# A change to a kernel

A Trainium2 kernel in Tile for eight cores. Each change is traced through the code before it is run; then its result is given, and at the end why.

## The inputs

From the reference program:

~~~python
kernel_name = 'mk_flamingo_gated_d1_seqx_r4_7cbdac'
~~~

The reference program's inputs, by name, type and shape, before any split over the cores:

~~~text
x: bfloat16 [4, 512, 256]
ctx_512: bfloat16 [4, 512, 128]
g_xattn: bfloat16 [1]
g_ffn: bfloat16 [1]
L0_xattn_Wk: bfloat16 [256, 256]
L0_xattn_bk: bfloat16 [256]
L0_xattn_Wq: bfloat16 [256, 256]
L0_xattn_bq: bfloat16 [256]
L0_xattn_Wv: bfloat16 [256, 256]
L0_xattn_bv: bfloat16 [256]
L0_xattn_Wck: bfloat16 [128, 256]
L0_xattn_bck: bfloat16 [256]
L0_xattn_Wcq: bfloat16 [256, 256]
L0_xattn_bcq: bfloat16 [256]
L0_xattn_Wcv: bfloat16 [128, 256]
L0_xattn_bcv: bfloat16 [256]
L0_xattn_Wp: bfloat16 [256, 256]
L0_xattn_bp: bfloat16 [256]
L0_ffn_router_w: bfloat16 [8, 256]
L0_ffn_w1: bfloat16 [8, 256, 512]
L0_ffn_w2: bfloat16 [8, 512, 256]
~~~

## The kernel

This version passes the check below. Lines that stand in the diff are not repeated here, as marked.

~~~python
import numpy as np
import concourse.bass as bass
import concourse.tile as tile
from concourse import mybir
from concourse.kernels.custom_comms.mesh import tile_mesh_allgather_device
F32 = mybir.dt.float32
BF16 = mybir.dt.bfloat16
U32 = mybir.dt.uint32
ACTF = mybir.ActivationFunctionType
ALU = mybir.AluOpType
GROUPS = [list(range(8))]
def input_shard_spec():
    b = ("core_a", "core_b")
    return {"x": (b, None, None), "ctx_512": (b, None, None)}
def _consts():
    m = np.zeros((2, 128, 64), np.float32)
    for p in range(2):
        k = np.arange(128)[:, None]
        i = np.arange(64)[None, :]
        m[p] = (k <= 2 * i + p).astype(np.float32)
    m = np.concatenate([m, m], axis=2)
    ev = np.zeros((128, 2), np.float32)
    r = np.arange(128)
# ... lines 24 to 40 stand in the diff
    from contextlib import ExitStack
# ... lines 42 to 252 stand in the diff
        st2 = T([128, 2, 6], F32, "st2")
        mv2 = T([128, 2, 2], F32, "mv2")
# ... lines 255 to 351 stand in the diff
~~~

## The check

Each version is built for the chip and then run in the instruction-level simulator with its race detector on. The run must end, and the outputs must be finite and agree with the reference within bounds. A version can fail by a data race, a semaphore race, a deadlock, NaN or inf, wrong values, a read of memory that it has not written, or a refusal by the build. The simulator fills memory that was never written with NaN and refuses most reads of bytes that still belong to an earlier tile. Tile gives a tile its slot at its first write; tiles of one tag take their slots in the order in which the code first writes them, while other ready work may be reordered; a deadlock over slots is found when the kernel is built.

## Change 1, to the kernel above

~~~diff
--- before.py
+++ after.py
@@ -24,17 +24,16 @@
     ev[:, 0] = ((r // 16) % 2 == 0)
     ev[:, 1] = ((r // 16) % 2 == 1)
     io = np.tile(np.arange(8, dtype=np.float32)[None], (128, 1))
-    misc = np.concatenate([ev, io], axis=1)
-    return m, misc, np.eye(128, dtype=np.float32)
+    misc = np.concatenate([ev, io, np.eye(128, dtype=np.float32)], axis=1)
+    return m, misc
 def kernel(tc, ins, outs):
     nc = tc.nc
     out = outs[0]
     pid = nc.partition_id()
     par = pid % 2
-    mask_np, misc_np, eye_np = _consts()
+    mask_np, misc_np = _consts()
     mask_d = nc.inline_tensor(mask_np)
     misc_d = nc.inline_tensor(misc_np)
-    eye_d = nc.inline_tensor(eye_np)
     x, ctx = ins["x"], ins["ctx_512"]
     W = {k[len("L0_xattn_"):]: v for k, v in ins.items() if k.startswith("L0_xattn_")}
     rw, w1, w2 = ins["L0_ffn_router_w"], ins["L0_ffn_w1"], ins["L0_ffn_w2"]
@@ -42,211 +41,195 @@
     with ExitStack() as es:
         cst = es.enter_context(tc.tile_pool(name="cst", bufs=1))
         wk = es.enter_context(tc.tile_pool(name="wk", bufs=2))
-        psS = es.enter_context(tc.tile_pool(name="psS", bufs=2, space=bass.MemoryType.PSUM))
-        psA = es.enter_context(tc.tile_pool(name="psA", bufs=2, space=bass.MemoryType.PSUM))
-        psM = es.enter_context(tc.tile_pool(name="psM", bufs=2, space=bass.MemoryType.PSUM))
+        psS = es.enter_context(tc.tile_pool(name="psS", bufs=3, space=bass.MemoryType.PSUM))
+        psA = es.enter_context(tc.tile_pool(name="psA", bufs=1, space=bass.MemoryType.PSUM))
+        psM = es.enter_context(tc.tile_pool(name="psM", bufs=1, space=bass.MemoryType.PSUM))
         def T(shape, dt, name):
             return cst.tile(shape, dt, name=name)
+        def WT(shape, dt, tag, bufs=2):
+            return wk.tile(shape, dt, tag=tag, name=tag, bufs=bufs)
+        def PS():
+            return psS.tile([128, 2, 512], F32, tag="s", name="s")
+        def PM(shape, dt):
+            return psM.tile(shape, dt, tag="m", name="m")
+        def PA():
+            return psA.tile([128, 512], F32, tag="a", name="a")
         xs = T([128, 4, 256], BF16, "xs")
         xv = x[0].rearrange("(t p) c -> p t c", p=128)
+        misc = T([128, 138], F32, "misc")
+        cs = T([128, 4, 128], BF16, "cs")
         nc.sync.dma_start(xs[:, 0:2, :], xv[:, 0:2, :])
-        nc.scalar.dma_start(xs[:, 2:4, :], xv[:, 2:4, :])
-        cs = T([128, 4, 128], BF16, "cs")
+        nc.scalar.dma_start(misc[:], misc_d[:, :])
         nc.sync.dma_start(cs[:], ctx[0].rearrange("(t p) c -> p t c", p=128))
-        eyef = T([128, 128], F32, "eyef")
-        nc.scalar.dma_start(eyef[:], eye_d[:, :])
-        misc = T([128, 10], F32, "misc")
-        nc.gpsimd.dma_start(misc[:], misc_d[:, :])
-        wt = {}
+        eyef = misc[:, 10:138]
+        wt, bt = {}, {}
         def loadw(n, eng):
             kk = W[n].shape[0] // 128
             t = T([128, kk, 256], BF16, "w_" + n)
             eng.dma_start(t[:], W[n].rearrange("(k p) o -> p k o", p=128))
             wt[n] = t
-        loadw("Wck", nc.sync)
+        def loadb(n, eng):
+            t = T([128, 2], BF16, "b_" + n)
+            eng.dma_start(t[:], W[n].rearrange("(c p) -> p c", p=128))
+            bt[n] = t
+        neghalf = T([128, 4], F32, "neghalf")
+        nc.gpsimd.memset(neghalf[:], -0.5)
+        loadb("bcq", nc.gpsimd)
+        loadb("bck", nc.gpsimd)
+        loadw("Wck", nc.scalar)
         loadw("Wcq", nc.scalar)
+        nc.sync.dma_start(xs[:, 2:4, :], xv[:, 2:4, :])
         loadw("Wcv", nc.sync)
-        loadw("Wk", nc.scalar)
+        loadw("Wk", nc.sync)
         loadw("Wq", nc.sync)
         loadw("Wv", nc.sync)
         loadw("Wp", nc.sync)
-        bt = {}
-        for n in ("bcq", "bck", "bq", "bk", "bv", "bcv"):
-            t = T([128, 2], BF16, "b_" + n)
-            nc.gpsimd.dma_start(t[:], W[n].rearrange("(c p) -> p c", p=128))
-            bt[n] = t
-        mask = T([128, 1, 128], BF16, "mask")
-        nc.gpsimd.dma_start(mask[:], mask_d[bass.ds(par, 1), :, :].rearrange("o p f -> p o f"))
-        gx = T([128, 2], BF16, "gx")
-        nc.gpsimd.dma_start(gx[:, 0:1], ins["g_xattn"][None, :].broadcast_to([128, 1]))
-        nc.gpsimd.dma_start(gx[:, 1:2], ins["g_ffn"][None, :].broadcast_to([128, 1]))
-        bpb = T([128, 256], BF16, "bpb")
-        nc.gpsimd.dma_start(bpb[:], W["bp"][None, :].broadcast_to([128, 256]))
-        rws = T([8, 256], BF16, "rws")
-        nc.gpsimd.dma_start(rws[:], rw[:, :])
         xq = T([128, 2, 256], BF16, "xq")
         xqv = x[0].rearrange("(t i two) c -> i t two c", t=2, two=2)
-        nc.gpsimd.dma_start(xq[:], xqv[:, :, bass.ds(par, 1), :].rearrange("i t o c -> i t (o c)"))
         w1s, w2s = [], []
         for e in range(8):
             a = T([128, 2, 512], BF16, f"w1_{e}")
             nc.sync.dma_start(a[:], w1[e].rearrange("(k p) f -> p k f", p=128))
+            w1s.append(a)
+        for e in range(8):
             b = T([128, 4, 256], BF16, f"w2_{e}")
             nc.sync.dma_start(b[:], w2[e].rearrange("(k p) f -> p k f", p=128))
-            w1s.append(a)
             w2s.append(b)
         eyeb = T([128, 128], BF16, "eyeb")
-        nc.vector.tensor_copy(eyeb[:], eyef[:])
-        neghalf = T([128, 4], F32, "neghalf")
-        nc.gpsimd.memset(neghalf[:], -0.5)
-        tg = T([128, 2], F32, "tg")
-        nc.scalar.activation(tg[:], gx[:], ACTF.Tanh)
-        va = {}
-        for n in ("v", "cv"):
-            va[n] = T([128, 4, 16, 17], BF16, "va_" + n)
-            nc.gpsimd.memset(va[n][:, :, :, 16:17], 1.0)
-        ps0 = [T([128, 4, 256], BF16, f"p0_{i}") for i in range(2)]
-        ps1 = [T([128, 2, 512], BF16, f"p1_{i}") for i in range(2)]
-        for t in ps0 + ps1:
-            nc.gpsimd.memset(t[:, :, 0:64], 0.0)
-        pcs = [T([128, 2, 512], BF16, f"pc_{i}") for i in range(2)]
-        bvs = T([128, 2], F32, "bvs")
-        nc.gpsimd.tensor_tensor(bvs[:], bt["bv"][:], bt["bcv"][:], ALU.add)
+        nc.vector.tensor_copy(eyeb[:], eyef)
         st = T([128, 4, 6], F32, "st")
         mv = T([128, 4, 2], F32, "mv")
         rs = T([128, 4], F32, "rs")
         rst = T([128, 4], F32, "rst")
         xn = T([128, 4, 256], BF16, "xn")
         xnT = T([128, 2, 512], BF16, "xnT")
-        for h in range(2):
+        def ln1_stats(h):
             for t in (2 * h, 2 * h + 1):
                 nc.vector.bn_stats(st[:, t, :], xs[:, t, :])
                 nc.vector.bn_aggr(mv[:, t, :], st[:, t, :])
             sl = slice(2 * h, 2 * h + 2)
             nc.vector.tensor_scalar(rs[:, sl], mv[:, sl, 1], 1e-5, None, ALU.add)
             nc.gpsimd.tensor_tensor(rst[:, sl], rs[:, sl], neghalf[:, sl], ALU.pow)
+        def ln1_apply(h):
             for t in (2 * h, 2 * h + 1):
                 nc.vector.tensor_scalar(xn[:, t, :], xs[:, t, :], mv[:, t, 0:1], rst[:, t:t + 1],
                                         ALU.subtract, ALU.mult)
-            pt = psM.tile([128, 2, 256], BF16, tag="m")
+        def ln1_T(h, pt):
             for k in range(2):
                 for t in range(2):
                     nc.tensor.transpose(pt[:, k, t * 128:(t + 1) * 128],
                                         xn[:, 2 * h + t, k * 128:(k + 1) * 128], eyeb[:])
-            nc.vector.tensor_copy(xnT[:, :, h * 256:(h + 1) * 256], pt[:])
-        cT = T([128, 512], BF16, "cT")
-        pt = psA.tile([128, 512], BF16, tag="a")
-        for t in range(4):
-            nc.tensor.transpose(pt[:, t * 128:(t + 1) * 128], cs[:, t, :], eyeb[:])
-        nc.scalar.copy(cT[:], pt[:])
+            nc.vector.tensor_copy(xnT[:, :, h * 256:(h + 1) * 256], pt)
         xnq = xnT.rearrange("c k (i two) -> c k i two", two=2)
-        def proj_k(n, src, kk, bias, dst):
-            for c in range(2):
-                pk = psS.tile([128, 1024], F32, tag="s")
-                for k in range(kk):
-                    rhs = src[:, k, :] if kk == 2 else src[:, :]
-                    nc.tensor.matmul(pk[:, 0:512], lhsT=wt[n][:, k, c * 128:(c + 1) * 128], rhs=rhs,
-                                     start=(k == 0), stop=(k == kk - 1))
-                nc.scalar.activation(dst[:, c, :], pk[:, 0:512], ACTF.Identity, bias=bias[:, c:c + 1])
-        def proj_q(n, bias, dst):
-            for c in range(2):
-                pq = psM.tile([128, 256], F32, tag="m")
-                for k in range(2):
-                    nc.tensor.matmul(pq[:], lhsT=wt[n][:, k, c * 128:(c + 1) * 128],
-                                     rhs=xnq[:, k, :, bass.ds(par, 1)],
-                                     start=(k == 0), stop=(k == 1))
-                for eo in range(2):
-                    nc.vector.tensor_scalar(dst[:, c, eo, :], pq[:], bias[:, c:c + 1],
-                                            misc[:, eo:eo + 1], ALU.add, ALU.mult)
-        def proj_v(n, src, kk, dst):
-            for t in range(4):
-                pv = psM.tile([128, 256], F32, tag="m")
-                for k in range(kk):
-                    lhs = src[:, k, t * 128:(t + 1) * 128] if kk == 2 else src[:, t * 128:(t + 1) * 128]
-                    nc.tensor.matmul(pv[:], lhsT=lhs, rhs=wt[n][:, k, :], start=(k == 0), stop=(k == kk - 1))
-                nc.vector.tensor_copy(dst[:, t, :, 0:16], pv.rearrange("p (h d) -> p h d", d=16))
-        bf = {}
-        for n in ("bcq", "bck", "bq", "bk"):
-            bf[n] = T([128, 2], F32, "bf_" + n)
-            nc.vector.tensor_copy(bf[n][:], bt[n][:])
         kcT = T([128, 2, 512], BF16, "kcT")
         kT = T([128, 2, 512], BF16, "kT")
         qcm = T([128, 2, 2, 256], BF16, "qcm")
         qm = T([128, 2, 2, 256], BF16, "qm")
-        proj_k("Wck", cT, 1, bf["bck"], kcT)
-        proj_q("Wcq", bf["bcq"], qcm)
-        proj_v("Wcv", cT, 1, va["cv"])
-        proj_k("Wk", xnT, 2, bf["bk"], kT)
-        proj_q("Wq", bf["bq"], qm)
-        proj_v("Wv", xnT, 2, va["v"])
-        xres = T([128, 2, 256], F32, "xres")
-        bps = T([128, 256], F32, "bps")
-        nc.vector.tensor_scalar(bps[:], bpb[:], tg[:, 0:1], None, ALU.mult)
-        for t in range(2):
-            nc.vector.tensor_tensor(xres[:, t, :], xq[:, t, :], bps[:], ALU.add)
-        rwT = T([128, 2, 8], F32, "rwT")
-        prw = psA.tile([128, 2, 8], BF16, tag="a")
-        for k in range(2):
-            nc.tensor.transpose(prw[:, k, :], rws[:, k * 128:(k + 1) * 128], eyeb[0:8, 0:8])
-        nc.vector.tensor_copy(rwT[:], prw[:])
-        cnt = {"n": 0}
-        def S_mm(out_ap, ksrc, qsrc, h, blk, q0, qn):
-            c, hh = divmod(h, 8)
-            s, eo = divmod(hh, 2)
-            nc.tensor.matmul(out_ap, lhsT=ksrc[32 * s:32 * s + 32, c, blk * 128:(blk + 1) * 128],
-                             rhs=qsrc[32 * s:32 * s + 32, c, eo, q0:q0 + qn], start=True, stop=True)
-        def PV_mm(acc, h, P_ap, vsrc, blk, first, last):
-            nc.tensor.matmul(acc[:, h * 17:h * 17 + 17], lhsT=P_ap, rhs=vsrc[:, blk, h, :],
-                             start=first, stop=last)
-        def cross_unit(t, u, acc):
+        va = {}
+        def proj_k(n, src, kk, bias, dst, c, pk, ev):
+            for k in range(kk):
+                rhs = src[:, k, :] if kk == 2 else src[:, :]
+                nc.tensor.matmul(pk, lhsT=wt[n][:, k, c * 128:(c + 1) * 128], rhs=rhs,
+                                 start=(k == 0), stop=(k == kk - 1))
+            if ev == "a":
+                nc.scalar.activation(dst[:, c, :], pk, ACTF.Identity, bias=bias[:, c:c + 1])
+            else:
+                nc.vector.tensor_scalar(dst[:, c, :], pk, bias[:, c:c + 1], None, ALU.add)
+        def proj_q(n, bias, dst, c, q0, qn, pq):
+            for k in range(2):
+                nc.tensor.matmul(pq, lhsT=wt[n][:, k, c * 128:(c + 1) * 128],
+                                 rhs=xnq[:, k, q0:q0 + qn, bass.ds(par, 1)],
+                                 start=(k == 0), stop=(k == 1))
+            for eo in range(2):
+                nc.vector.tensor_scalar(dst[:, c, eo, q0:q0 + qn], pq, bias[:, c:c + 1],
+                                        misc[:, eo:eo + 1], ALU.add, ALU.mult)
+        def proj_v(n, src, kk, dst, t, pv):
+            for k in range(kk):
+                lhs = src[:, k, t * 128:(t + 1) * 128] if kk == 2 else src[:, t * 128:(t + 1) * 128]
+                nc.tensor.matmul(pv, lhsT=lhs, rhs=wt[n][:, k, :], start=(k == 0), stop=(k == kk - 1))
+            nc.vector.tensor_copy(dst[:, t, :, 0:16], pv.rearrange("p (h d) -> p h d", d=16))
+        bf = {}
+        for n in ("bcq", "bck", "bq", "bk"):
+            bf[n] = T([128, 2], F32, "bf_" + n)
+        cT = T([128, 512], BF16, "cT")
+        ps0 = [T([128, 4, 256], BF16, f"p0_{i}") for i in range(3)]
+        ps1 = [T([128, 2, 512], BF16, f"p1_{i}") for i in range(3)]
+        pcs = [T([128, 2, 512], BF16, f"pc_{i}") for i in range(3)]
+        mask = T([128, 1, 128], BF16, "mask")
+        class Unit:
+            pass
+        def heads2(u):
             c, i = divmod(u, 4)
-            ha = 8 * c + [0, 1, 4, 5][i]
-            hb = ha + 2
-            s = psS.tile([128, 2, 512], F32, tag="s")
-            for j in range(4):
-                for b, h in enumerate((ha, hb)):
-                    S_mm(s[:, b, j * 128:(j + 1) * 128], kcT, qcm, h, j, t * 128, 128)
-            P = pcs[u % 2]
-            nc.scalar.activation(P[:], s[:], ACTF.Exp, scale=0.25)
-            for b, h in enumerate((ha, hb)):
-                for j in range(4):
-                    PV_mm(acc, h, P[:, b, j * 128:(j + 1) * 128], va["cv"], j, j == 0, j == 3)
-        def self0_unit(u, acc):
-            c, i = divmod(u, 2)
-            heads = [8 * c + 4 * i + d for d in range(4)]
-            s = psS.tile([128, 2, 512], F32, tag="s")
+            ha = 8 * c + (0, 4, 1, 5)[i]
+            return ha, ha + 2
+        def mk(kind, t, u):
+            U = Unit()
+            U.kind, U.t, U.u = kind, t, u
+            if kind == "c":
+                U.heads = heads2(u)
+                U.ksrc, U.qsrc, U.v = kcT, qcm, "cv"
+                U.blocks = [(j, j * 128, t * 128, 128, j * 128) for j in range(4)]
+                U.P = pcs[u % 3]
+            elif t == 0:
+                U.heads = tuple(4 * u + d for d in range(4))
+                U.ksrc, U.qsrc, U.v = kT, qm, "v"
+                U.blocks = [(1, 0, 64, 64, 0), (0, 64, 0, 128, 128)]
+                U.P = ps0[u % 3]
+            else:
+                U.heads = heads2(u)
+                U.ksrc, U.qsrc, U.v = kT, qm, "v"
+                U.blocks = [(3, 0, 192, 64, 0), (2, 64, 128, 128, 128), (0, 192, 128, 128, 256),
+                            (1, 320, 128, 128, 384)]
+                U.P = ps1[u % 3]
+            return U
+        def S_ops(U):
+            U.s = PS()
+            nh = len(U.heads)
+            res = []
             for b in range(2):
-                for d in range(2):
-                    h = heads[2 * b + d]
-                    S_mm(s[:, b, d * 256:d * 256 + 64], kT, qm, h, 1, 64, 64)
-                    S_mm(s[:, b, d * 256 + 64:d * 256 + 192], kT, qm, h, 0, 0, 128)
-            P = ps0[u % 2]
-            nc.scalar.activation(P[:, :, 64:256],
-                                 s.rearrange("p b (d f) -> p (b d) f", f=256)[:, :, 0:192],
-                                 ACTF.Exp, scale=0.25)
-            nc.vector.tensor_tensor(P[:, :, 64:192], P[:, :, 64:192],
-                                    mask[:].broadcast_to([128, 4, 128]), ALU.mult)
-            for k, h in enumerate(heads):
-                PV_mm(acc, h, P[:, k, 0:128], va["v"], 1, True, False)
-                PV_mm(acc, h, P[:, k, 128:256], va["v"], 0, False, True)
-        def self1_unit(u, acc):
-            c, i = divmod(u, 4)
-            ha = 8 * c + [0, 1, 4, 5][i]
-            hb = ha + 2
-            s = psS.tile([128, 2, 512], F32, tag="s")
-            for j, (o, q0, qn) in ((3, (0, 192, 64)), (2, (64, 128, 128)), (0, (192, 128, 128)), (1, (320, 128, 128))):
-                for b, h in enumerate((ha, hb)):
-                    S_mm(s[:, b, o:o + qn], kT, qm, h, j, q0, qn)
-            P = ps1[u % 2]
-            nc.scalar.activation(P[:, :, 64:512], s[:, :, 0:448], ACTF.Exp, scale=0.25)
-            nc.vector.tensor_tensor(P[:, :, 64:192], P[:, :, 64:192],
-                                    mask[:].broadcast_to([128, 2, 128]), ALU.mult)
-            for b, h in enumerate((ha, hb)):
-                for n, j in enumerate((3, 2, 0, 1)):
-                    PV_mm(acc, h, P[:, b, n * 128:(n + 1) * 128], va["v"], j, n == 0, n == 3)
+                ops = []
+                hs = U.heads[b:b + 1] if nh == 2 else U.heads[2 * b:2 * b + 2]
+                for d, h in enumerate(hs):
+                    c, hh = divmod(h, 8)
+                    s, eo = divmod(hh, 2)
+                    for (j, o, q0, qn, _) in U.blocks:
+                        base = o + d * 256
+                        ops.append((U.s[:, b, base:base + qn],
+                                    U.ksrc[32 * s:32 * s + 32, c, j * 128:(j + 1) * 128],
+                                    U.qsrc[32 * s:32 * s + 32, c, eo, q0:q0 + qn]))
+                res.append(ops)
+            return res
+        def S_emit(us):
+            lists = []
+            for U in us:
+                lists += S_ops(U)
+            n = max(len(l) for l in lists)
+            for i in range(n):
+                for l in lists:
+                    if i < len(l):
+                        nc.tensor.matmul(l[i][0], lhsT=l[i][1], rhs=l[i][2], start=True, stop=True)
+        def E_emit(U):
+            if U.kind == "c":
+                nc.scalar.activation(U.P[:], U.s[:], ACTF.Exp, scale=0.25)
+            elif U.t == 0:
+                nc.scalar.activation(U.P[:, :, 64:256],
+                                     U.s.rearrange("p b (d f) -> p (b d) f", f=256)[:, :, 0:192],
+                                     ACTF.Exp, scale=0.25)
+                nc.vector.tensor_tensor(U.P[:, :, 64:192], U.P[:, :, 64:192],
+                                        mask[:].broadcast_to([128, 4, 128]), ALU.mult)
+            else:
+                nc.scalar.activation(U.P[:, :, 64:512], U.s[:, :, 0:448], ACTF.Exp, scale=0.25)
+                nc.vector.tensor_tensor(U.P[:, :, 64:192], U.P[:, :, 64:192],
+                                        mask[:].broadcast_to([128, 2, 128]), ALU.mult)
+        def PV_emit(U, acc):
+            for d, h in enumerate(U.heads):
+                n = len(U.blocks)
+                for i, (j, _, _, _, po) in enumerate(U.blocks):
+                    nc.tensor.matmul(acc[:, h * 17:h * 17 + 17], lhsT=U.P[:, d, po:po + 128],
+                                     rhs=va[U.v][:, j, h, :], start=(i == 0), stop=(i == n - 1))
         def norm(acc, dst):
             av = acc[:, 0:272].rearrange("p (h d) -> p h d", d=17)
-            r = wk.tile([128, 16, 1], F32, tag="rden")
+            r = WT([128, 16, 1], F32, "rden")
             nc.vector.reciprocal(r[:], av[:, :, 16:17])
             nc.vector.tensor_tensor(dst.rearrange("p (h d) -> p h d", d=16), av[:, :, 0:16],
                                     r[:].broadcast_to([128, 16, 16]), ALU.mult)
@@ -255,97 +238,260 @@
         x1 = T([128, 2, 256], F32, "x1")
         gates = T([128, 2, 8], F32, "gates")
         x2T = T([128, 2, 2, 128], BF16, "x2T")
-        def attn(t):
-            accc = psA.tile([128, 512], F32, tag="a")
-            yc = wk.tile([128, 256], BF16, tag="yc")
-            for u in range(8):
-                cross_unit(t, u, accc)
-            norm(accc, yc[:])
-            accs = psA.tile([128, 512], F32, tag="a")
-            if t == 0:
-                for u in range(4):
-                    self0_unit(u, accs)
-            else:
-                for u in range(8):
-                    self1_unit(u, accs)
-            ysf = wk.tile([128, 256], BF16, tag="ysf")
-            norm(accs, ysf[:])
-            y = wk.tile([128, 256], BF16, tag="y")
-            nc.vector.tensor_tensor(y[:], ysf[:], yc[:], ALU.add)
-            return y
-        def mid(t, y):
-            py = psM.tile([128, 2, 128], BF16, tag="m")
-            yT = wk.tile([128, 2, 128], BF16, tag="yT")
-            for k in range(2):
-                nc.tensor.transpose(py[:, k, :], y[:, k * 128:(k + 1) * 128], eyeb[:])
-                nc.vector.tensor_scalar(yT[:, k, :], py[:, k, :], bvs[:, k:k + 1], None, ALU.add)
-            pa = psM.tile([128, 256], F32, tag="m")
+        ycT = T([128, 2, 2, 128], BF16, "ycT")
+        hpre = T([128, 8, 512], BF16, "hpre")
+        tg = T([128, 2], F32, "tg")
+        bvs = T([128, 2], F32, "bvs")
+        xres = T([128, 2, 256], F32, "xres")
+        rwT = T([128, 2, 8], F32, "rwT")
+        bpb = T([128, 256], BF16, "bpb")
+        gx = T([128, 2], BF16, "gx")
+        rws = T([8, 256], BF16, "rws")
+        def cross_end(t, acc):
+            yc = WT([128, 256], BF16, "yc")
+            norm(acc, yc[:])
+            return yc
+        def cross_T(t, yc):
+            py = PM([128, 2, 128], BF16)
+            for k in range(2):
+                nc.tensor.transpose(py[:, k, :], yc[:, k * 128:(k + 1) * 128], eyeb[:])
+            for k in range(2):
+                nc.vector.tensor_scalar(ycT[:, t, k, :], py[:, k, :], bvs[:, k:k + 1], None, ALU.add)
+        def mid(t, acc, fill=None):
+            ys = WT([128, 256], BF16, "ys")
+            norm(acc, ys[:])
+            if fill:
+                fill(0)
+            py = PM([128, 2, 128], BF16)
+            for k in range(2):
+                nc.tensor.transpose(py[:, k, :], ys[:, k * 128:(k + 1) * 128], eyeb[:])
+            yT = WT([128, 2, 128], BF16, "yT")
+            nc.vector.tensor_tensor(yT[:], py[:], ycT[:, t], ALU.add)
+            pa = PM([128, 256], F32)
             for k in range(2):
                 nc.tensor.matmul(pa[:], lhsT=yT[:, k, :], rhs=wt["Wp"][:, k, :], start=(k == 0), stop=(k == 1))
             nc.vector.scalar_tensor_tensor(x1[:, t, :], pa[:], tg[:, 0:1], xres[:, t, :], ALU.mult, ALU.add)
             nc.vector.bn_stats(st2[:, t, :], x1[:, t, :])
             nc.vector.bn_aggr(mv2[:, t, :], st2[:, t, :])
-            r0 = wk.tile([128, 2], F32, tag="r0")
+            r0 = WT([128, 2], F32, "r0")
             nc.vector.tensor_scalar(r0[:, 0:1], mv2[:, t, 1:2], 1e-5, None, ALU.add)
             nc.gpsimd.tensor_tensor(r0[:, 1:2], r0[:, 0:1], neghalf[:, 0:1], ALU.pow)
-            xn2 = wk.tile([128, 256], F32, tag="xn2")
+            xn2 = WT([128, 256], F32, "xn2")
             nc.vector.tensor_scalar(xn2[:], x1[:, t, :], mv2[:, t, 0:1], r0[:, 1:2], ALU.subtract, ALU.mult)
-            px = psM.tile([128, 2, 128], F32, tag="m")
-            for k in range(2):
-                nc.tensor.transpose(px[:, k, :], xn2[:, k * 128:(k + 1) * 128], eyef[:])
+            if fill:
+                fill(1)
+            px = PM([128, 2, 128], F32)
+            for k in range(2):
+                nc.tensor.transpose(px[:, k, :], xn2[:, k * 128:(k + 1) * 128], eyef)
             nc.vector.tensor_copy(x2T[:, t, :, :], px[:])
-            x2f = wk.tile([128, 2, 128], F32, tag="x2f")
+            x2f = WT([128, 2, 128], F32, "x2f")
             nc.vector.tensor_copy(x2f[:], px[:])
-            pl = psM.tile([128, 8], F32, tag="m")
+            return x2f
+        def router(t, x2f):
+            pl = PM([128, 8], F32)
             for k in range(2):
                 nc.tensor.matmul(pl[:], lhsT=x2f[:, k, :], rhs=rwT[:, k, :], start=(k == 0), stop=(k == 1))
-            lg = wk.tile([128, 8], F32, tag="lg")
+            lg = WT([128, 8], F32, "lg")
             nc.vector.tensor_copy(lg[:], pl[:])
-            mx = wk.tile([128, 8], F32, tag="mx")
-            ix = wk.tile([128, 8], U32, tag="ix")
+            mx = WT([128, 8], F32, "mx")
+            ix = WT([128, 8], U32, "ix")
             nc.vector.max_with_indices(mx[:], ix[:], lg[:])
-            ixf = wk.tile([128, 2], F32, tag="ixf")
+            ixf = WT([128, 2], F32, "ixf")
             nc.vector.tensor_copy(ixf[:], ix[:, 0:2])
-            d = wk.tile([128, 4], F32, tag="d")
+            d = WT([128, 4], F32, "d")
             nc.vector.tensor_tensor(d[:, 0:1], mx[:, 0:1], mx[:, 1:2], ALU.subtract)
             nc.scalar.activation(d[:, 1:2], d[:, 0:1], ACTF.Tanh, scale=0.5)
-            hg = wk.tile([128, 2], F32, tag="hg")
+            hg = WT([128, 2], F32, "hg")
             nc.vector.tensor_scalar(hg[:, 0:1], d[:, 1:2], 0.5, 0.5, ALU.mult, ALU.add)
             nc.vector.tensor_scalar(hg[:, 1:2], d[:, 1:2], -0.5, 0.5, ALU.mult, ALU.add)
             nc.vector.tensor_scalar(hg[:], hg[:], tg[:, 1:2], None, ALU.mult)
-            gb = wk.tile([128, 2, 8], F32, tag="gb")
+            gb = WT([128, 2, 8], F32, "gb")
             for s in range(2):
                 nc.vector.tensor_scalar(gb[:, s, :], misc[:, 2:10], ixf[:, s:s + 1], hg[:, s:s + 1],
                                         ALU.is_equal, ALU.mult)
             nc.vector.tensor_tensor(gates[:, t, :], gb[:, 0, :], gb[:, 1, :], ALU.add)
-        def moe(t):
-            yacc = x1[:, t, :]
-            o = T([128, 256], BF16, f"o{t}")
-            ya = [T([128, 256], F32, f"ya{t}_{i}") for i in range(2)]
-            for e in range(8):
-                ph = psS.tile([128, 1024], F32, tag="s")
-                for f in range(4):
-                    for k in range(2):
-                        nc.tensor.matmul(ph[:, f * 128:(f + 1) * 128],
-                                         lhsT=w1s[e][:, k, f * 128:(f + 1) * 128], rhs=x2T[:, t, k, :],
-                                         start=(k == 0), stop=(k == 1))
-                hT = wk.tile([128, 512], BF16, tag="hT", bufs=3)
-                nc.scalar.activation(hT[:], ph[:, 0:512], ACTF.Gelu)
-                po = psM.tile([128, 256], F32, tag="m")
-                for f in range(4):
-                    nc.tensor.matmul(po[:], lhsT=hT[:, f * 128:(f + 1) * 128], rhs=w2s[e][:, f, :],
-                                     start=(f == 0), stop=(f == 3))
-                dst = o[:] if e == 7 else ya[e % 2][:]
-                nc.vector.scalar_tensor_tensor(dst, po[:], gates[:, t, e:e + 1], yacc, ALU.mult, ALU.add)
-                yacc = dst
+        def w1_mm(t, e, ph):
+            for f in range(4):
+                for k in range(2):
+                    nc.tensor.matmul(ph[:, f * 128:(f + 1) * 128],
+                                     lhsT=w1s[e][:, k, f * 128:(f + 1) * 128], rhs=x2T[:, t, k, :],
+                                     start=(k == 0), stop=(k == 1))
+        def w2_mm(e, hT, po):
+            for f in range(4):
+                nc.tensor.matmul(po, lhsT=hT[:, f * 128:(f + 1) * 128], rhs=w2s[e][:, f, :],
+                                 start=(f == 0), stop=(f == 3))
+        o_t = [T([128, 256], BF16, f"o{t}") for t in range(2)]
+        ya = [[T([128, 256], F32, f"ya{t}_{i}") for i in range(2)] for t in range(2)]
+        yacc = [x1[:, 0, :], x1[:, 1, :]]
+        def comb(t, e, po):
+            dst = o_t[t][:] if e == 7 else ya[t][e % 2][:]
+            nc.vector.scalar_tensor_tensor(dst, po, gates[:, t, e:e + 1], yacc[t], ALU.mult, ALU.add)
+            yacc[t] = dst
+        def send(t):
             every = T([128, 8, 256], BF16, f"every{t}")
-            tile_mesh_allgather_device(tc, every[:], o[:], "R p f -> S p R f", replica_groups=GROUPS, stream=t)
+            tile_mesh_allgather_device(tc, every[:], o_t[t][:], "R p f -> S p R f", replica_groups=GROUPS, stream=t)
             ov = out.rearrange("b (t i p) c -> t i b (p c)", t=2, p=2)
             nc.sync.dma_start(ov[t], every.rearrange("i (b p) c -> i b (p c)", p=2))
-        with tc.manual_schedule(engines={mybir.EngineType.Activation}):
-            y0 = attn(0)
-            y1 = attn(1)
-            mid(0, y0)
-            mid(1, y1)
-            moe(0)
-            moe(1)
+        ET = mybir.EngineType
+        with tc.manual_schedule(engines={ET.Activation, ET.PE, ET.DVE, ET.Pool}):
+            nc.scalar.preload_act_table(ACTF.Exp)
+            ln1_stats(0)
+            pt = PM([128, 512], BF16)
+            for t in range(4):
+                nc.tensor.transpose(pt[:, t * 128:(t + 1) * 128], cs[:, t, :], eyeb[:])
+            nc.scalar.copy(cT[:], pt[:])
+            for n in ("bcq", "bck"):
+                nc.vector.tensor_copy(bf[n][:], bt[n][:])
+            ln1_apply(0)
+            loadb("bq", nc.gpsimd)
+            loadb("bk", nc.gpsimd)
+            nc.gpsimd.dma_start(gx[:, 0:1], ins["g_xattn"][None, :].broadcast_to([128, 1]))
+            pk = PS()
+            proj_k("Wck", cT, 1, bf["bck"], kcT, 0, pk[:, 0, :], "a")
+            ln1_T(0, PA().bitcast(BF16)[:, 0:512].rearrange("p (k f) -> p k f", k=2))
+            pq = PM([128, 128], F32)
+            proj_q("Wcq", bf["bcq"], qcm, 0, 0, 128, pq[:])
+            proj_k("Wck", cT, 1, bf["bck"], kcT, 1, pk[:, 1, :], "a")
+            units = ([mk("c", 0, u) for u in range(8)] + [mk("s", 0, u) for u in range(4)] +
+                     [mk("c", 1, u) for u in range(8)] + [mk("s", 1, u) for u in range(8)])
+            N = len(units)
+            S_emit(units[0:2])
+            E_emit(units[0])
+            pq = PM([128, 128], F32)
+            proj_q("Wcq", bf["bcq"], qcm, 1, 0, 128, pq[:])
+            ln1_stats(1)
+            nc.gpsimd.dma_start(gx[:, 1:2], ins["g_ffn"][None, :].broadcast_to([128, 1]))
+            va["v"] = T([128, 4, 16, 17], BF16, "va_v")
+            va["cv"] = T([128, 4, 16, 17], BF16, "va_cv")
+            nc.gpsimd.memset(va["cv"][:, :, :, 16:17], 1.0)
+            nc.gpsimd.memset(va["v"][:, :, :, 16:17], 1.0)
+            nc.gpsimd.dma_start(mask[:], mask_d[bass.ds(par, 1), :, :].rearrange("o p f -> p o f"))
+            for t_ in ps0 + ps1:
+                nc.gpsimd.memset(t_[:, :, 0:64], 0.0)
+            loadb("bv", nc.gpsimd)
+            loadb("bcv", nc.gpsimd)
+            nc.gpsimd.dma_start(bpb[:], W["bp"][None, :].broadcast_to([128, 256]))
+            nc.gpsimd.dma_start(xq[:], xqv[:, :, bass.ds(par, 1), :].rearrange("i t o c -> i t (o c)"))
+            nc.gpsimd.dma_start(rws[:], rw[:, :])
+            accs = {}
+            st_ = {}
+            def f_vc(t):
+                pv = PM([128, 256], F32)
+                proj_v("Wcv", cT, 1, va["cv"], t, pv[:])
+            def f_v(t):
+                pv = PM([128, 256], F32)
+                proj_v("Wv", xnT, 2, va["v"], t, pv[:])
+            def f_k(c):
+                pk = PM([128, 512], F32)
+                proj_k("Wk", xnT, 2, bf["bk"], kT, c, pk[:], "d")
+            def f_q(c):
+                pq = PM([128, 256], F32)
+                proj_q("Wq", bf["bq"], qm, c, 0, 256, pq[:])
+            def f_qc1(c):
+                pq = PM([128, 128], F32)
+                proj_q("Wcq", bf["bcq"], qcm, c, 128, 128, pq[:])
+            def f_x23():
+                ln1_apply(1)
+                ln1_T(1, PM([128, 2, 256], BF16))
+            def f_b():
+                for n in ("bq", "bk"):
+                    nc.vector.tensor_copy(bf[n][:], bt[n][:])
+            def f_res():
+                nc.scalar.activation(tg[:], gx[:], ACTF.Tanh)
+                nc.vector.tensor_tensor(bvs[:], bt["bv"][:], bt["bcv"][:], ALU.add)
+                bps = T([128, 256], F32, "bps")
+                nc.vector.tensor_scalar(bps[:], bpb[:], tg[:, 0:1], None, ALU.mult)
+                for t in range(2):
+                    nc.vector.tensor_tensor(xres[:, t, :], xq[:, t, :], bps[:], ALU.add)
+                prw = PM([128, 2, 8], BF16)
+                for k in range(2):
+                    nc.tensor.transpose(prw[:, k, :], rws[:, k * 128:(k + 1) * 128], eyeb[0:8, 0:8])
+                nc.vector.tensor_copy(rwT[:], prw[:])
+            def f_w1(e):
+                ph = PM([128, 512], F32)
+                w1_mm(0, e, ph)
+                nc.vector.tensor_copy(hpre[:, e, :], ph[:])
+            def f_mid0():
+                st_["x2f0"] = mid(0, accs["s0"])
+            def f_router0():
+                router(0, st_["x2f0"])
+            fills = {
+                0: [lambda: f_vc(0), lambda: f_vc(1), lambda: f_vc(2), lambda: f_vc(3)],
+                1: [f_x23], 2: [f_b, lambda: f_k(0)], 3: [lambda: f_q(0)],
+                4: [lambda: f_k(1)], 5: [lambda: f_q(1)],
+                6: [lambda: f_v(0), lambda: f_v(1)], 7: [lambda: f_v(2), lambda: f_v(3)],
+                8: [f_res, lambda: f_qc1(0)], 9: [lambda: f_qc1(1)],
+                10: [lambda: cross_T(0, st_["yc0"])],
+                12: [f_mid0], 13: [f_router0],
+                21: [lambda: cross_T(1, st_["yc1"])],
+            }
+            for e in range(8):
+                fills.setdefault(14 + e + (e > 5), []).append(lambda e=e: f_w1(e))
+            key = lambda U: U.kind + str(U.t)
+            last = {}
+            for i, U in enumerate(units):
+                last[key(U)] = i
+            def after_PV(i):
+                U = units[i]
+                if last[key(U)] == i:
+                    if U.kind == "c":
+                        st_["yc%d" % U.t] = cross_end(U.t, accs[key(U)])
+            def PV(i):
+                U = units[i]
+                if key(U) not in accs:
+                    accs[key(U)] = PA()
+                PV_emit(U, accs[key(U)])
+                after_PV(i)
+            for i in range(0, N, 2):
+                if i > 0:
+                    E_emit(units[i])
+                for f in fills.get(i, []):
+                    f()
+                if i > 0:
+                    PV(i - 1)
+                E_emit(units[i + 1])
+                if i + 2 < N:
+                    S_emit(units[i + 2:i + 4])
+                for f in fills.get(i + 1, []):
+                    f()
+                PV(i)
+            PV(N - 1)
+            hT0 = {}
+            def g0(e):
+                hT0[e] = WT([128, 512], BF16, "hT0", 8)
+                nc.scalar.activation(hT0[e][:], hpre[:, e, :], ACTF.Gelu)
+            for e in range(8):
+                g0(e)
+            def w2pair(t, e, hts):
+                po = PS()
+                for d in range(2):
+                    w2_mm(e + d, hts[e + d], po[:, d, 0:256])
+                for d in range(2):
+                    comb(t, e + d, po[:, d, 0:256])
+            def fill1(n):
+                pass
+            x2f1 = mid(1, accs["s1"], fill1)
+            w2pair(0, 0, hT0)
+            w2pair(0, 2, hT0)
+            router(1, x2f1)
+            w2pair(0, 4, hT0)
+            w2pair(0, 6, hT0)
+            send(0)
+            hT1 = {}
+            def w1pair(e):
+                ph = PS()
+                for d in range(2):
+                    w1_mm(1, e + d, ph[:, d, :])
+                h = WT([128, 2, 512], BF16, "hT1", 4)
+                nc.scalar.activation(h[:], ph[:], ACTF.Gelu)
+                for d in range(2):
+                    hT1[e + d] = h[:, d, :]
+            w1pair(0)
+            w1pair(2)
+            w2pair(1, 0, hT1)
+            w1pair(4)
+            w2pair(1, 2, hT1)
+            w1pair(6)
+            w2pair(1, 4, hT1)
+            w2pair(1, 6, hT1)
+            send(1)
~~~

### Trace

1. The hunks in order.
   - Constants: the identity moves into `misc`, now [128,138]; `eye_d` goes.
   - Pools: `psS` bufs 3, `psA` bufs 1, `psM` bufs 1. Helpers `PS`, `PM`, `PA`, `WT` are added.
   - Loads: reordered across the sync, scalar and gpsimd queues. `eyef` becomes `misc[:, 10:138]`.
   - Projections: split per column group; they take the PSUM destination as an argument.
   - Attention: `Unit` objects with `S_emit`, `E_emit`, `PV_emit`. The P tiles become three deep.
   - `mid` is split from `router`. `ycT` holds the transposed cross result. `hpre` holds pre-Gelu values.
   - Schedule: ACT, PE, DVE and Pool in written order, with a `fills` table around a loop over 28 units.
   - Tail: `w2pair`, `w1pair`, two sends.

2. PSUM space. A `PS` tile is 2*512*4 = 4096 bytes, two banks; three make 6. `PA` is one bank and `PM` one bank. The total is 8 of 8, so it fits exactly.

3. Identity. `misc` has columns 0:2 parity, 2:10 iota, 10:138 eye. `eyeb` copies `eyef`, and `misc[:, 2:10]` is still the iota. `nc.scalar.dma_start(misc[:], misc_d[:, :])` writes all 138 columns before these reads.

4. Do the three `psS` slots lock up? `pk` takes one, and `S_emit(units[0:2])` the other two. At i=0, E(0) and E(1) are written before `S_emit(units[2:4])`, which needs the `pk` slot (read by the two Identity activations) and the slot of unit 0 (read by E(0)). At i=2, S(4) and S(5) need the slots of units 1 and 2, read by E(1) and E(2), both written above. Each wait points backwards in the written order, so no cycle forms. In the tail, `w2pair` and `w1pair` each read their tile through DVE or ACT before a fourth one is asked for.

5. The single `psM` slot: each `PM` tile has its last reader written before the next `PM` is first written. In `mid`, `py` is read by the `yT` add before `pa`, and `pa` by `scalar_tensor_tensor` before `px`. `f_x23`, `f_res` and `f_w1` have the same form. No cycle.

6. P tiles. E(i+1) overwrites the buffer of unit i-2, whose PV was written in the preceding trip. The ring of three holds. `ps0` and `ps1` columns 0:64 are cleared by the Pool memset, and the exponentials write the rest from 64 on.

7. Row tiles. For u=0 and u=1 of the cross units the heads are (0,2) and (4,6), so `s` is 0,1,2,3, each list in its own bank `b` of its own tile. For self units of t=0, bank 0 gets heads 4u and 4u+1, both on one row group, and bank 1 the next row group. The Trainium skill's PSUM page says that different row tiles must not write one bank at the same time; here each bank of one tile sees a single row tile, and the next tile on a slot waits for the reads of the old one (step 4), so that suspicion closes.

8. Operands of the loop. `kT` comes at fills 2 and 4, `qm` at 3 and 5, both before `S_emit(units[8:10])` at i=6. `qcm` columns 128:256 come at fills 8 and 9, before S(12) at i=10. `va["cv"]` comes at fills 0, before PV(0); `va["v"]` at 6 and 7, before PV(8).

9. The accumulator `PA` and its consumers. Units 0 to 7 are c0, 8 to 11 are s0, 12 to 19 are c1, 20 to 27 are s1. For an even i the trip is: E(i); `fills.get(i, [])`; `PV(i - 1)`; E(i+1); S(i+2), S(i+3); fills i+1; `PV(i)`. So an even fill runs ahead of PV(i-1), and an odd fill i+1 runs after PV(i-1) but ahead of PV(i).

10. cross_T(0) is fill 10. `yc0` is set by `after_PV(7)`, at i=8 in PV(7). Fill 10 comes one trip later, so it is in place. cross_T(1) is fill 21: PV(19) sits at i=20 after fill 20, and fill 21 follows it, so `yc1` exists.

11. `f_mid0` is `12: [f_mid0]`. Has all of s0 been accumulated by then? At i=10: fills 10, PV(9), E(11), S(12), S(13), fills 11, PV(10). At i=12: E(12), then fill 12, which is `mid(0, accs["s0"])`, and only after it `PV(i - 1)`, which is PV(11). Unit 11 is u=3 of s0, with `U.heads = tuple(4 * u + d for d in range(4))` = 12,13,14,15, columns 204 to 271 of the accumulator.

12. What does `mid` read? `norm` takes `av = acc[:, 0:272]` and runs `nc.vector.reciprocal(r[:], av[:, :, 16:17])` over all 16 heads, then multiplies all 16. PV(8), PV(9), PV(10) have written columns 0 to 203 only. The later PV(11) becomes a write after the read, so dependency tracking keeps the wrong order rather than repairing it. With PE and DVE in written order, no schedule brings PV(11) forward.

13. Which bytes lie in columns 204:272? `psA` has one slot. Its previous holder was `accs["c0"]`, first the `ln1_T` scratch. c0 wrote all 272 columns in PV(0) to PV(7) and was released after `cross_end(0)`. `accs["s0"]` then took the bank at PV(8). Columns 204 to 271 therefore still carry c0's sums under an earlier tile, and the simulator refuses such a read. On silicon the result would be finite but wrong for heads 12 to 15.

14. Remaining places. `mid(1, accs["s1"], fill1)` follows `PV(N - 1)`, so s1 is complete. `f_w1(e)` runs from fill 14, after `x2T[:, 0]` is written by `mid(0)`. `router(0)` at 13 follows `mid`. `f_res` at 8 gives `tg`, `bvs`, `xres` before their readers. The Pool operations touch only SBUF. Each DVE instruction with PSUM input has one PSUM tensor: `yT` takes `py` with `ycT`, and `comb` takes `po` with SBUF operands.

15. Weighing. The slot cycles close and the operands are legal, so the build should go through. The one fault is certain on every schedule: `norm` inside fill 12 reads heads 12 to 15 of the s0 accumulator before PV(11) has written them, in bytes left by the c0 accumulator. The forecast is a refused read of another tile's data; wrong values would follow only if that read were let through.

Verdict before the run: it reads memory that it has not written, or goes out of bounds (chance of passing: 4 in 100).

### Result

The version read memory that it had not written, or went out of bounds.

~~~text
concourse.bass_interp.WorkerFailure: Worker process crashed during simulation: 1 (exit code 1), 2 (exit code 1), 3 (exit code 1), 4 (exit code 1), 5 (exit code 1), 6 (exit code 1), 7 (exit code 1), 8 (exit code 1)
Worker 1 raised RuntimeError: Attempt to read data for psum tensor a_560 (id: 35) accessed memory that's potentially conflicting with
- a_353 (line 56, id: 15)
(The other workers' errors are in this exception's `raised`, and on stderr.)
~~~

## Trying a fix

Steps 11 to 13 found it: `a_560` (id: 35) fits the s0 accumulator, `a_353` (line 56, id: 15) likely c0's, both from `PA`. `12: [f_mid0]` must become an entry of fill 13, after PV(11) and before PV(12) claims the slot. No other fill reads too early.

~~~diff
--- before.py
+++ after.py
@@ -423,5 +423,5 @@
                 8: [f_res, lambda: f_qc1(0)], 9: [lambda: f_qc1(1)],
                 10: [lambda: cross_T(0, st_["yc0"])],
-                12: [f_mid0], 13: [f_router0],
+                13: [f_mid0, f_router0],
                 21: [lambda: cross_T(1, st_["yc1"])],
             }
~~~

At i=12 the order becomes PV(11), E(13), S(14), S(15), `f_mid0`, `f_router0`, PV(12). All 272 columns are then written before `norm`, and c1 takes the single `psA` slot after it. The `psM` tiles still follow one another, and `x2T` precedes fill 14, so no slot cycle appears. What remains is a fault hidden behind the early stop: the two sends under a written Pool order, or the bf16 rounding of `hpre`. Neither looks likely. Chance of passing: 88 in 100.

The patched version passed the check.

The run confirms the reordering: with `f_mid0` in fill 13 the whole check passes; the version was not run on a chip. The patch cures the fault: `norm` follows PV(11) and still precedes PV(12). It gives up one separation: PV(11), E(13), S(14) and S(15) no longer stand between `mid(0)` and the router, which now follow each other in one fill. The rest of the change stays.

## Why change 1 failed

Rule: by the check's statement, most reads of bytes that still belong to an earlier tile are refused. Tile orders conflicting accesses to a tile as the code writes them, so a write that the code places after a read cannot feed that read. Before the change, `attn` called `norm(accs, ysf[:])` after its loop over all self units, and `mid(0, y0)` came after `attn`.

A chip would be harmed too (not run): nothing there refuses the read, and the PSUM page of the Trainium skill says that `first_mm` clears bits and leaves data, so heads 12 to 15 would be normalized from the cross sums, finite and wrong.

The trace in hindsight. The forecast was right, and steps 11 to 13 decided it. The crash came during simulation, so the build had gone through; that settles the slot questions of steps 4 and 5 for the builder. The pass of the patched version agrees with step 15, which named this as the one fault: no second one showed behind it. The finite wrong values on silicon, in step 13, were not run.

To carry over. When a consumer of an accumulator is placed in a software-pipelined fill table, write out one trip and check that its slot comes after the last accumulating call, here PV(11), and before the next tile takes the bank.
